# A change to a kernel

A Trainium2 kernel in raw Bass. Each change is traced through the code before it is run; then its result is given, and at the end why.

## The inputs

From the reference program:

~~~python
kernel_name = 'mk_seq_postln_d2_jaxref_r4_39dff5'
~~~

The reference program's inputs, by name, type and shape:

~~~text
L0_attn_x: float32 [2, 2048, 256]
L0_attn_wq: float32 [256, 256]
L0_attn_wk: float32 [64, 256]
L0_attn_wv: float32 [64, 256]
L0_attn_wo: float32 [256, 256]
L0_ffn_router_w: float32 [256, 8]
L0_ffn_router_b: float32 [8]
L0_ffn_w_c_fc: float32 [8, 256, 1024]
L0_ffn_b_c_fc: float32 [8, 1, 1024]
L0_ffn_w_gate: float32 [8, 256, 1024]
L0_ffn_b_gate: float32 [8, 1, 1024]
L0_ffn_w_c_proj: float32 [8, 1024, 256]
L0_ffn_b_c_proj: float32 [8, 1, 256]
L1_attn_wq: float32 [256, 256]
L1_attn_w_down: float32 [256, 128]
L1_attn_wk_up: float32 [128, 256]
L1_attn_wv_up: float32 [128, 256]
L1_attn_wo: float32 [256, 256]
L1_ffn_wqkv: float32 [2, 256, 1536]
L1_ffn_q_scale: float32 [2, 64]
L1_ffn_k_scale: float32 [2, 64]
L1_ffn_wo: float32 [2, 512, 256]
L1_ffn_ln_g: float32 [2, 256]
L1_ffn_ln_b: float32 [2, 256]
L1_ffn_w1: float32 [2, 256, 1364]
L1_ffn_b1: float32 [2, 1364]
L1_ffn_w2: float32 [2, 682, 256]
L1_ffn_b2: float32 [2, 256]
~~~

## The kernel

This version passes the check below. Parts that the changes do not touch are left out, as marked.

~~~python
from contextlib import ExitStack
import numpy as np
import concourse.bass as bass
from concourse import mybir
F32 = mybir.dt.float32
F32R = mybir.dt.float32r
BF16 = mybir.dt.bfloat16
U32 = mybir.dt.uint32
ALU = mybir.AluOpType
ACT = mybir.ActivationFunctionType
AX = mybir.AxisListType.X
ds = bass.ds
P = 128
B, S, D = 2, 2048, 256
# ... lines 15 to 17 left out
CH = 512
CPB = S // CH
SUB = CH // P
NH, HD = 16, 16
GRP = 4
NG = NH // GRP
NIT = B * NG
NKV = 4
VW = 2 * HD
PAGE = 64
# ... lines 28 to 48 left out
def wait_apart(eng, semaphore, value, fence):
    eng.wait_ge(semaphore, value + 1)
    eng.sem_inc(fence, 1)
def layer0_projections(nc, sem, xT, wqT, wkT, wvT, qh, ql, kh, kl, vs):
    NKD = NKV * HD
    STORES = 2 * KC + 2 + SUB
    with ExitStack() as ctx:
        sb = lambda n, s, t: ctx.enter_context(nc.sbuf_tensor("A_" + n, s, t))
# ... lines 57 to 75 left out
        def _(pool):
            for w, src in ((wq, wqT), (wk, wkT), (wv, wvT)):
                pool.dma_start(w[:], src.rearrange("(kc p) n -> p kc n", p=P)).then_inc(w_in, 16)
# ... lines 79 to 134 left out
        def _(sp):
            with sp.Fori(0, B) as b:
                with sp.Fori(0, CPB // 2) as pair:
                    for u in range(2):
                        n = b * CPB + pair * 2 + u
                        col = pair * (2 * CH) + u * CH
                        sp.wait_ge(lo_done, n + 2)
                        for m in range(KC):
                            for dst, src in ((qh, qhi), (ql, qlo)):
                                sp.dma_start(dst[ds(b * D + m * P, P), ds(col, CH)], src[:, u, m].bitcast(F32)).then_inc(stored[u], 16)
                        for dst, src in ((kh, khi), (kl, klo)):
                            sp.dma_start(dst[ds(b * NKD, NKD), ds(col, CH)], src[:, u].bitcast(F32)).then_inc(stored[u], 16)
                        vs_v = vs.rearrange("(bb g t) e -> bb t g e", bb=B, g=NG)
                        for s in range(SUB):
                            sp.dma_start(vs_v[ds(b, 1), ds(col + s * P, P)].rearrange("o t g e -> (o t) g e"),
                                         v[:, u, s]).then_inc(stored[u], 16)
            for u in range(2):
                sp.wait_ge(stored[u], 16 * STORES * (TOK // CH // 2) + 1)
def attention(nc, sem, tag, nk, page, qh, ql, kh, kl, vs, mask_qk, ident_bf, ident, ot):
    R = 3 * HD
    PAR = GRP // 2
# ... lines 156 to 161 stand in the diff
    pieces = []
    for qb in range(NQ):
        full, rest = divmod((qb + 1) * P, CH)
        for kc in range(full + (rest > CH // 2)):
            pieces += [(qb, kc, min(CH, (qb + 1) * P - kc * CH), [h]) for h in range(GRP)]
        if 0 < rest <= CH // 2:
            pieces += [(qb, full, rest, [u, u + 2]) for u in range(2)]
    NP = len(pieces)
    steps = [(qc, kb) for qc in range(NC4) for kb in range(SUB * (qc + 1))]
    NS = len(steps)
    closes = [max(j for j, pc in enumerate(pieces) if pc[0] // SUB == c) for c in range(NC4)]
# ... lines 173 to 179 stand in the diff
    NE = len(ring)
    slots, taken = [], 0
    for kind, _, _ in ring:
        slots.append(taken % RING)
        taken += kind != "fold"
    cut = [NE * (t + AHEAD) // NS for t in range(NS + 1)]
    def exists(k, e):
        return not isinstance(k, int) or 0 <= k - ring[e][2] < NIT
    def spread(i, t):
        return [(i + e // NE, e % NE) for e in range(cut[t], cut[t + 1]) if exists(i + e // NE, e % NE)]
    opening = [(0, e) for e in range(cut[0]) if exists(0, e)]
    with ExitStack() as ctx:
        sb = lambda n, s, t: ctx.enter_context(nc.sbuf_tensor(tag + n, s, t))
# ... lines 193 to 199 stand in the diff
        m = sb("m", [P, P], F32R)
# ... lines 201 to 212 stand in the diff
        mt_done, mr_done, m_in = sem(tag + "mt_done"), sem(tag + "mr_done"), sem(tag + "m_in")
        fence = sem(tag + "fence")
        s_done, pv_done = sem(tag + "s_done"), sem(tag + "pv_done")
        e_done = [sem(f"{tag}e_done{i}") for i in range(2)]
        cleared = sem(tag + "cleared")
        o_done, o_out = sem(tag + "o_done"), [sem(f"{tag}o_out{i}") for i in range(2)]
        sem.start()
        block = ctx.enter_context(nc.Block())
# ... lines 221 to 227 stand in the diff
                for u in range(2):
                    body(pair * 2 + u + 1, 1 - u, pair + 1)
            body(NIT - 1, (NIT - 1) % 2, NIT // 2)
        def static(i, n):
# ... lines 232 to 239 stand in the diff
                k_rows = lambda a, u: (a[ds(i * HD, HD), :].unsqueeze(1) if nk == 1 else
                                       a[ds(i * (GRP * HD), GRP * HD), :].rearrange("(a b e) t -> b e a t", b=2, e=HD)[u])
                for u in range(2):
                    for r, (a, c) in enumerate(((qh, kh), (ql, kh), (qh, kl))):
                        rows = slice(64 * u + r * HD, 64 * u + (r + 1) * HD)
                        pool.dma_start(qs[s][rows].bitcast(F32), q_rows(a)[u]).then_inc(q_in[s], 16)
                        pool.dma_start(ks[s][rows].bitcast(F32), k_rows(c, u)).then_inc(q_in[s], 16)
                pool.dma_start(v[s][:], vs[ds(i * S, S), :].rearrange("(kb p) (h e) -> p kb h e", p=P, e=VW)
                               ).then_inc(q_in[s], 16)
            def clear(i, t):
                qc, kb = steps[t]
                off = (kb - SUB * qc) * P
# ... lines 252 to 263 stand in the diff
            for s in range(2):
                for u in range(2):
                    pool.dma_start(ks[s][64 * u + R:64 * u + R + 2].bitcast(F32).rearrange("r a (c t) -> r (a c) t", t=CH),
                                   one[:].unsqueeze(1).to_broadcast([2, NA * NC4, CH])).then_inc(c_in, 16)
            load(1, 1)
            def split(k, e, clears):
                kind, c, late = ring[e]
                if kind != "fold":
                    return
                if clears is not None:
                    wait_apart(pool, cleared, clears, fence)
                wait_apart(pool, folded, (k - late) * NC4 + c + 1, fence)
                wait_apart(pool, mt_done, (k - late) * NC4 + c, fence)
                parts = m[:, 0:2 * GRP * SUB].rearrange("p (b r n) -> p r b n", b=2, r=2)
                whole = mfold[:].rearrange("p b a j -> p b (a j)")
                pool.tensor_copy(parts[:, 0], whole).then_inc(m_hi, 1)
# ... lines 280 to 284 left out
            def body(i, s, half):
                for t, (qc, kb) in enumerate(steps):
                    if kb >= SUB * qc:
                        clear(i, t)
                    if t == SUB and not isinstance(i, int):
                        wait_apart(pool, pv_done, i * NS, fence)
                        load(i + 1, 1 - s)
                    for k, e in spread(i, t):
# ... lines 293 to 295 left out
        def _(sp):
            def m_row(k, e, s):
# ... lines 298 to 300 left out
                for u in range(2):
                    sp.dma_start(qs[s][64 * u + R:64 * u + R + 2, c].bitcast(F32).rearrange("r a (j t) -> r (a j) t", t=P),
                                 mrow[u * GRP * SUB:(u + 1) * GRP * SUB]).then_inc(m_in, 16)
# ... lines 304 to 306 left out
            for k, e in opening:
                if ring[e][0] == "turn":
                    m_row(k, e, 0)
            def body(i, s, half):
                for t, (qc, kb) in enumerate(steps):
                    for e in range(cut[t], cut[t + 1]):
                        if ring[e % NE][0] == "turn" and exists(i + e // NE, e % NE):
                            m_row(i + e // NE, e % NE, (s + e // NE) % 2)
                    if kb == 0:
                        if qc:
                            out(i, qc - 1)
                        elif not static(i, 0):
                            out(i - 1, NC4 - 1)
            all_iterations(sp, body)
            out(NIT - 1, NC4 - 1)
            for c in range(2):
                sp.wait_ge(o_out[c], 16 * (NC4 // 2 * NIT) + 1)
        @block.tensor
        def _(pe):
            def free(k, e):
                for back in range(1, 2 * NE):
                    g = e - back
                    kk, n = k + g // NE, g % NE
                    if ring[n][0] != "fold" and slots_at(g) == slots[e] and exists(kk, n):
# ... lines 331 to 333 left out
                kind, j, late = ring[n]
                if kind == "piece":
                    pe.wait_ge(max_done, kk * NP + j + 2)
                else:
                    pe.wait_ge(mr_done, (kk - late) * NC4 + j + 2)
            def slots_at(g):
                return slots[g % NE]
            def event(k, e, s):
                kind, j, late = ring[e]
                if kind == "fold":
                    return
                t = pm[slots[e]]
                free(k, e)
                if kind == "turn":
                    pe.wait_ge(m_all, (k - late) * NC4 + j + 2)
                    pe.transpose(t[:, 0:P], m[:].bitcast(F32), idf[:]).then_inc(mt_done, 1)
# ... lines 350 to 365 stand in the diff
                off = max(0, kb - SUB * qc) * P
                if kb >= SUB * qc:
                    pe.wait_ge(cleared, i * NQ + masked(t) + 2)
                for pr in range(2):
                    pe.wait_ge(e_done[pr], i * NS + t + 2)
                if kb == 0:
# ... lines 372 to 384 stand in the diff
                        for n in range(a, min(z, len(events))):
                            nxt, e = events[n]
# ... lines 387 to 411 stand in the diff
                kind, c, late = ring[e]
                if kind != "turn":
                    return
                act.wait_ge(mt_done, (k - late) * NC4 + c + 2)
                act.wait_ge(m_in, (k - late) * (NC4 * 32) + c * 32 + 1)
                act.activation(mrow[:], pm[slots[e]][0:2 * GRP * SUB, 0:P], ACT.Copy, scale=-1.0).then_inc(mr_done, 1)
            for k, e in opening:
                m_rows(k, e)
            def body(i, s, half):
                for t, (qc, kb) in enumerate(steps):
# ... lines 422 to 430 stand in the diff
            all_iterations(act, body)
        @block.vector
        def _(dve):
            def event(k, e):
# ... lines 435 to 445 stand in the diff
                    dve.tensor_reduce(mfold[:].rearrange("p b a j -> p (b a) j"),
                                      mpart[:, :, :, j * SUB:(j + 1) * SUB].rearrange("p b a q k -> p (b a) q k"),
                                      AX, ALU.max).then_inc(folded, 1)
            def copy_out(i, qc):
                dve.wait_ge(pv_done, i * NS + sum(SUB * (c + 1) for c in range(qc + 1)) + 1)
                if not (isinstance(i, int) and i == 0 and qc < 2):
# ... lines 452 to 470 stand in the diff
TOPK = 2
CAP = int(1.2 * TOPK * S // E_)
ROWS = B * CAP
class Chain:
    def __init__(self, eng, semaphore, per):
        self.eng, self.sem, self.per, self.n, self.base = eng, semaphore, per, 0, 0
    def start(self, i):
        self.base, self.n = i * self.per, 0
    def link(self, ins):
        self.n += 1
        ins.then_inc(self.sem, 1)
        self.eng.wait_ge(self.sem, self.base + self.n + 1)
    def end(self):
        assert self.n == self.per, self.n
def attention_output(nc, sem, tag, ot, woT, x_src, X, ident, router, xp, inverse):
    with ExitStack() as ctx:
        sb = lambda n, s, t: ctx.enter_context(nc.sbuf_tensor(tag + n, s, t))
# ... lines 488 to 600 left out
        def _(dve):
# ... lines 602 to 605 left out
            def body(n, b, pair, u):
                ch.start(n)
                dve.wait_ge(mm_done, n + 2)
                for k in range(2):
                    last = dve.tensor_tensor(y[:, 2 * k:2 * k + 2], pb[k][:].rearrange("p (s c) -> p s c", c=D),
                                             X[:, ds(n * SUB + 2 * k, 2), :], ALU.add)
# ... lines 612 to 633 left out
            def keep_logits(n):
                if router:
                    dve.wait_ge(lg_done, n + 2)
                    dve.tensor_tensor(router[2][:, ds(n * SUB, SUB), :],
                                      pb[4][:, 0:SUB * E_].rearrange("p (s e) -> p s e", e=E_),
                                      rb[:].unsqueeze(1).to_broadcast([P, SUB, E_]), ALU.add).then_inc(lg_kept, 1)
# ... lines 640 to 642 left out
        def _(sp):
            def body(n, b, pair, u):
                sp.wait_ge(c_ready, n + 1)
                for m in range(KC):
# ... lines 647 to 650 left out
                    sp.dma_start(den[:, u, m], inverse[ds(b * NH + m * (NH // KC), NH // KC), cols].unsqueeze(1)
                                 .to_broadcast([NH // KC, HD, CH])).then_inc(a_in[u], 16)
            heads = ot.rearrange("(g r) t -> g r t", r=VW)[:, HD]
            sp.dma_start(sums[:], heads.rearrange("g (q t) -> g q t", t=CH)).then_inc(sums_in, 16)
# ... lines 655 to 660 left out
def route(nc, sem, LG, tri, iota8, ones, slot_s, slot_g, prob):
# ... lines 662 to 664 left out
    with ExitStack() as ctx:
        sb = lambda n, s, t: ctx.enter_context(nc.sbuf_tensor("D_" + n, s, t))
# ... lines 667 to 685 left out
        c_in, dch, oh_done, cum_done = sem("D_c_in", 0), sem("D_dch"), sem("D_oh"), sem("D_cum")
# ... lines 687 to 690 left out
        def _(sp):
            for dst, src in ((trs, tri), (on, ones), (io, iota8)):
                sp.dma_start(dst[:], src).then_inc(c_in, 16)
        @block.tensor
        def _(pe):
            pe.wait_ge(c_in, 48)
# ... lines 697 to 705 left out
        def _(dve):
# ... lines 707 to 711 left out
            dve.wait_ge(c_in, 48)
# ... lines 713 to 722 left out
            for b in range(B):
                for k in range(NK):
                    last = dve.tensor_tensor(
                        oh[:, b, k], io[:].unsqueeze(1).to_broadcast([P, QT, E_]),
                        ixf[:, k, b * QT:(b + 1) * QT].unsqueeze(2).to_broadcast([P, QT, E_]), ALU.is_equal)
# ... lines 728 to 733 left out
            while step < SEQ:
                dve.tensor_copy(c[:, :, 0:step], a[:, :, 0:step])
                link(dve.tensor_tensor(c[:, :, step:SEQ], a[:, :, step:SEQ], a[:, :, 0:SEQ - step], ALU.add))
                a, c, step = c, a, step * 2
            link(dve.tensor_tensor(pos[:], pc[:].rearrange("p (b s e) -> p b s e", b=B, e=E_), a[:], ALU.add))
            link(dve.tensor_tensor(c[:], pos[:], oh[:].rearrange("p b k t e -> p b (k t) e"), ALU.mult))
            link(dve.tensor_reduce(pf[:].rearrange("p b k t -> p b (k t)"), c[:], AX, ALU.add))
            for b in range(B):
                for k in range(NK):
                    last = dve.tensor_scalar(base[:, b, k], ixf[:, k, b * QT:(b + 1) * QT], float(ROWS),
                                             float(b * CAP - 1), ALU.mult, ALU.add)
# ... lines 745 to 747 left out
            link(dve.tensor_tensor(of[:], of[:], pf[:], ALU.add))
            dve.tensor_tensor(slot_s[:], of[:], base[:], ALU.add)
            dve.tensor_tensor(slot_g[:], g[:], base[:], ALU.add)
            dve.wait_ge(e2_done, 2)
            link(dve.tensor_scalar(den[:], e2[:], 1.0, None, ALU.add))
# ... lines 753 to 757 left out
def experts(nc, sem, X, slot_s, ein, eout, wfc, bfc, wgate, bgate, wproj, bproj, ident):
# ... lines 759 to 765 left out
    with ExitStack() as ctx:
        sb = lambda n, s, t: ctx.enter_context(nc.sbuf_tensor("E_" + n, s, t))
# ... lines 768 to 786 left out
        c_in, sent = sem("E_c_in", 0), sem("E_sent", 0)
# ... lines 788 to 790 left out
        z_done, s_done, a_done, o_mm, o_done = sem("E_z"), sem("E_s"), sem("E_a"), sem("E_omm"), sem("E_od")
# ... lines 792 to 796 left out
        def _(pool):
            def load_weights(e, s):
                for dst, src, kc in ((wfg[:, 0], wfc, KC), (wfg[:, 1], wgate, KC), (wp[:], wproj, HT)):
                    pool.dma_start(dst, src[ds(e * kc * P, kc * P), :].rearrange("(k p) n -> p k n", p=P)
# ... lines 801 to 803 left out
                pool.dma_start(bp[:, s], bproj[ds(e, 1), :].to_broadcast([P, D])).then_inc(w_in[s], 16)
            def load_rows(e, s):
                rows = e * ROWS
                pool.dma_start(xin[:, s, 0:XT - 1], ein[ds(rows, (XT - 1) * P), :].rearrange("(t p) c -> p t c", p=P)
                               ).then_inc(x_in[s], 16)
                pool.dma_start(xin[0:LAST, s, XT - 1], ein[ds(rows + (XT - 1) * P, LAST), :]).then_inc(x_in[s], 16)
# ... lines 810 to 839 left out
        def _(pe):
            pe.wait_ge(c_in, 16)
            def turn(pair, s, c):
# ... lines 843 to 852 left out
            def body(pair, s, c, nxt):
# ... lines 854 to 856 left out
                for ht in range(HT):
# ... lines 858 to 860 left out
                    for i, bank in enumerate((pH, pG)):
                        for kc in range(KC):
                            for j, (pw, px) in enumerate(PARTS):
# ... lines 864 to 866 left out
                if nxt:
                    turn(*nxt)
# ... lines 869 to 872 left out
                for j in range(k):
                    r = min(P, ROWS - (t + j) * P)
                    for ht in range(HT):
                        for i, (pa, pw) in enumerate(PARTS):
# ... lines 877 to 880 left out
            every(pe, turn, body)
        @block.scalar
        def _(act):
# ... lines 884 to 890 left out
            def silu(q, ht, w):
# ... lines 892 to 894 left out
                act.activation(sl[:, ht % 2, 0:w], z[:, ht % 2, 0:w], ACT.Silu).then_inc(s_done, 1)
            def body(pair, s, c, nxt):
                q, w = number(pair, s, c), width(*chunks[c])
                if c == 0:
                    act.wait_ge(w_in[s], pair * (16 * W_LOADS) + 16 * W_LOADS)
                    act.wait_ge(hg_done, q * HT + 1)
                    for g in range(WG):
                        cols = slice(g * WC, (g + 1) * WC)
                        act.activation(wfg_p[0][:, :, :, cols], wfg[:, :, :, cols], ACT.Copy).then_inc(whi_done, 1)
                for ht in range(HT):
# ... lines 905 to 911 left out
                    if c == 0 and ht < WG:
                        part = slice(ht * (HT // WG), (ht + 1) * (HT // WG))
# ... lines 914 to 919 left out
        def _(dve):
            for s in (z_done, a_done, s_done):
# ... lines 922 to 929 left out
            def low(q, ht, w):
                dve.wait_ge(s_done, q * HT + ht + 4)
                dve.tensor_tensor(a[1][:, ht, 0:w], sl[:, ht % 2, 0:w], a[0][:, ht, 0:w].bitcast(F32), ALU.subtract
                                  ).then_inc(a_done, 1)
            def body(pair, s, c, nxt):
                q, (t, k) = number(pair, s, c), chunks[c]
                e, w = pair * 2 + s, width(t, k)
                if c == 0:
                    for g in range(WG):
                        cols = slice(g * WC, (g + 1) * WC)
# ... lines 940 to 942 left out
                for ht in range(HT):
                    dve.wait_ge(hs_done, q * HT + ht + 2)
                    dve.wait_ge(s_done, q * HT + ht + 2)
                    dve.scalar_tensor_tensor(z[:, ht % 2, 0:w], pG[ht % 2][:, 0:w], bg[:, s, ht:ht + 1],
                                             hs[:, ht % 2, 0:w], ALU.add, ALU.mult).then_inc(z_done, 1)
                    if ht:
                        low(q, ht - 1, w)
                    if c == 0 and ht < WG:
                        part = slice(ht * (HT // WG), (ht + 1) * (HT // WG))
# ... lines 952 to 959 left out
                for j in range(k):
                    r = min(P, ROWS - (t + j) * P)
                    last = dve.tensor_tensor(ob[0:r, j], pO[j // 2][0:r, j % 2 * D:(j % 2 + 1) * D], bp[0:r, s], ALU.add)
# ... lines 963 to 965 left out
        def _(sp):
            sp.dma_start(idf[:], ident).then_inc(c_in, 16)
            with sp.Fori(0, E_) as e:
                for c, (t, k) in enumerate(chunks):
                    w = width(t, k)
                    sp.wait_ge(o_done, e * NCH + c + 2)
                    rows = e * ROWS + t * P
                    whole = k if w == k * P else k - 1
                    sp.dma_start(eout[ds(rows, whole * P), :].rearrange("(t p) c -> p t c", p=P), ob[:, 0:whole]
                                 ).then_inc(o_out, 16)
                    if whole < k:
                        sp.dma_start(eout[ds(rows + whole * P, LAST), :], ob[0:LAST, whole]).then_inc(o_out, 16)
            sp.wait_ge(o_out, 16 * (NCH + 1) * E_ + 1)
def combine_and_project(nc, sem, X, eout, slot_g, prob, cos, sin, wq, wqs, wdown, wk, wks, wv, ident,
# ... lines 980 to 984 left out
    with ExitStack() as ctx:
        sb = lambda n, s, t: ctx.enter_context(nc.sbuf_tensor("F_" + n, s, t))
# ... lines 987 to 997 left out
        wt = {n: sb("w" + n, [P, KC, D], F32) for n in ("q", "qs")}
        wd = sb("wd", [P, KC, LAT], F32)
        wkt = {n: sb("w" + n, [LAT, D], F32) for n in ("k", "ks", "v")}
# ... lines 1001 to 1009 left out
        c_in, got, eps_set = sem("F_c_in", 0), [sem(f"F_got{b}", 0) for b in range(B)], sem("F_eps")
# ... lines 1011 to 1039 left out
        def _(pe):
            pe.wait_ge(c_in, 16 * 9)
            def turn(n):
# ... lines 1043 to 1048 left out
            def body(n, b, c, nxt):
# ... lines 1050 to 1054 left out
                for j in range(RJ):
# ... lines 1056 to 1059 left out
                    for i, name in enumerate(("q", "qs") if j < KC else ("k", "ks")):
# ... lines 1061 to 1068 left out
                if nxt is not None:
                    turn(nxt)
# ... lines 1071 to 1074 left out
            skewed(pe, turn, body)
# ... lines 1076 to 1112 left out
        def _(dve):
            ch, cj = Chain(dve, nch, 2 * SUB + 2 + SUB - 1), Chain(dve, jch, RJ)
            dve.wait_ge(c_in, 16 * 9)
            dve.sem_inc(r_read, 2)
            def first(n):
# ... lines 1118 to 1120 left out
                for s in range(SUB):
                    tile = n * SUB + s
                    t0 = Y[:, ds(tile, 1), 0, :].rearrange("p o c -> p (o c)")
                    ch.link(dve.scalar_tensor_tensor(y[:, s], t0, prob[:, 0, ds(tile, 1)],
                                                     X[:, ds(tile, 1), :].rearrange("p o c -> p (o c)"),
                                                     ALU.mult, ALU.add))
                for s in range(SUB):
                    tile = n * SUB + s
                    t0 = Y[:, ds(tile, 1), 1, :].rearrange("p o c -> p (o c)")
                    ch.link(dve.scalar_tensor_tensor(y[:, s], t0, prob[:, 1, ds(tile, 1)], y[:, s],
                                                     ALU.mult, ALU.add))
# ... lines 1132 to 1149 left out
            def body(n, b, c, nxt):
# ... lines 1151 to 1153 left out
                for j in range(RJ):
# ... lines 1155 to 1160 left out
                    dve.tensor_tensor(r[:, j % 2], t1[:], t2[:], ALU.add).then_inc(r_done, 1)
# ... lines 1162 to 1169 left out
        def _(sp):
            sp.dma_start(idf[:], ident).then_inc(c_in, 16)
            for n, src in (("q", wq), ("qs", wqs)):
                sp.dma_start(wt[n][:], src.rearrange("(kc p) n -> p kc n", p=P)).then_inc(c_in, 16)
            sp.dma_start(wd[:], wdown.rearrange("(kc p) n -> p kc n", p=P)).then_inc(c_in, 16)
            for n, src in (("k", wk), ("ks", wks), ("v", wv)):
                sp.dma_start(wkt[n][:], src).then_inc(c_in, 16)
            sp.dma_start(co[:], cos).then_inc(c_in, 16)
            sp.dma_start(si[:], sin).then_inc(c_in, 16)
            vs_v = vs.rearrange("(bb g t) e -> bb t g e", bb=B, g=NG)
            def body(n, b, c):
                sp.wait_ge(lo_done, n + 2)
                for j in range(RJ):
                    for dst, src in (((qh, hi), (ql, lo)) if j < KC else ((kh, hi), (kl, lo))):
                        sp.dma_start(dst[ds(b * D + j % KC * P, P), ds(c * CH, CH)], src[:, j].bitcast(F32)
# ... lines 1185 to 1191 left out
LH, LD = 8, 64
INNER = LH * LD
WIN = S // P
# ... lines 1195 to 1198 left out
PADS = S + 1
# ... lines 1200 to 1206 left out
def local_projections(nc, sem, tag, xp, wqkv, tab, scales, ident, qT, kT, ve):
# ... lines 1208 to 1210 left out
    with ExitStack() as ctx:
        sb = lambda n, s, t: ctx.enter_context(nc.sbuf_tensor(tag + n, s, t))
# ... lines 1213 to 1221 left out
        R = sb("R", [P, 2, WIN, LD], F32)
# ... lines 1223 to 1236 left out
        c_in, h_in, v_set = sem(tag + "c_in", 0), [sem(f"{tag}h_in{u}", 0) for u in range(2)], sem(tag + "vs")
# ... lines 1238 to 1246 left out
        def skewed(eng, first, mul, turn):
            M = WIN // 2
            with eng.Fori(0, B) as b:
# ... lines 1250 to 1252 left out
                with eng.Fori(0, M - 2) as m:
                    for u in range(2):
                        mul(b, m * 2 + u + 2, m + 1, u, (b, m * 2 + u + 3, m + 1 + u, 1 - u))
                        turn(b, m * 2 + u, m, u)
# ... lines 1257 to 1265 left out
        def _(sp):
            sp.dma_start(w[:], wqkv.rearrange("(kc p) n -> p kc n", p=P)).then_inc(c_in, 16)
            sp.dma_start(tb[:], tab.rearrange("(k w p) d -> p k w d", p=P, w=WIN)).then_inc(c_in, 16)
            sp.dma_start(sc[:].rearrange("p k d -> p (k d)"), scales.to_broadcast([P, 2 * LD])).then_inc(c_in, 16)
            sp.dma_start(idf[:], ident).then_inc(c_in, 16)
# ... lines 1271 to 1281 left out
            def turn(b, w_, m, u):
# ... lines 1283 to 1291 left out
        def _(pe):
            for s in (t_done, v_mm, qt_done):
                pe.sem_inc(s, 1)
            pe.wait_ge(c_in, 64)
# ... lines 1296 to 1318 left out
            def turn(b, w_, m, u):
# ... lines 1320 to 1329 left out
        def _(act):
            act.wait_ge(v_set, 2)
            act.wait_ge(c_in, 64)
# ... lines 1333 to 1351 left out
            def turn(b, w_, m, u):
# ... lines 1353 to 1368 left out
        def _(dve):
            dve.wait_ge(c_in, 64)
# ... lines 1371 to 1387 left out
            def rotate(b, w_, u):
# ... lines 1389 to 1395 left out
                dve.tensor_tensor(t1[:, u], t1[:, u], t2[:, u], ALU.add).then_inc(r_done, 1)
# ... lines 1397 to 1399 left out
            def mul(b, w_, m, u, nxt):
# ... lines 1401 to 1411 left out
                dve.tensor_tensor(qn[:, u].rearrange("p j h e -> p (j h) e"),
                                  pqk[u][:].rearrange("p j (h e) -> p (j h) e", e=LD),
                                  rn[:, u].unsqueeze(2).to_broadcast([P, NB, LD]), ALU.mult).then_inc(qn_done, 1)
            def turn(b, w_, m, u):
# ... lines 1416 to 1418 left out
def local_attention(nc, sem, tag, qT, kT, ve, wo, masks, ident_bf, ident, X, xp):
# ... lines 1420 to 1422 left out
    with ExitStack() as ctx:
        sb = lambda n, s, t: ctx.enter_context(nc.sbuf_tensor(tag + n, s, t))
# ... lines 1425 to 1427 left out
        pr = sb("pr", [P, 2, LH, 2 * P], F32)
# ... lines 1429 to 1437 left out
        idb = sb("idb", [P, P], BF16)
# ... lines 1439 to 1443 left out
        c_in = sem(tag + "c_in", 0)
        in_, v_in = [sem(f"{tag}in{u}", 0) for u in range(2)], [sem(f"{tag}vin{u}", 0) for u in range(2)]
        s_done, m_done, nm_done = [sem(f"{tag}s{j}") for j in range(2)], sem(tag + "m"), sem(tag + "nm")
        e_done, r_done, p_done = [sem(f"{tag}e{j}") for j in range(2)], sem(tag + "r"), [sem(f"{tag}p{j}") for j in range(2)]
# ... lines 1448 to 1467 left out
        def _(pool):
            for dst, src in ((w[:], wo.rearrange("(g p) n -> p g n", p=P)), (idb[:], ident_bf), (idf[:], ident),
                             (mk[:], masks.rearrange("(w p) k -> p w k", p=P))):
                pool.dma_start(dst, src).then_inc(c_in, 16)
# ... lines 1472 to 1494 left out
        def _(sp):
            def body(n, b, win, m, u):
                sp.wait_ge(s_done[1], n + 1)
# ... lines 1498 to 1506 left out
        def _(pe):
            pe.sem_inc(o_mm, 1)
            pe.sem_inc(s_done[1], 1)
            pe.wait_ge(c_in, 64)
            def scores(n, u, m):
                pe.wait_ge(in_[u], m * 32 + 32)
                for j in range(2):
                    pe.wait_ge(e_done[j], n + 1)
# ... lines 1515 to 1521 left out
                    last.then_inc(s_done[j], 1)
            def turn(r, n, u):
# ... lines 1524 to 1530 left out
            def weigh(r, n, u):
                pe.wait_ge(te_done[r % 2], n * 2 + r // 2 + 2)
                for s in range(2):
                    for i in range(2):
                        h = 2 * r + i
                        last = pe.matmul(pO[LD * i:LD * (i + 1), r * P:(r + 1) * P], v[:, u, s, h * VE:h * VE + LD],
                                         pT[:, r, i, s], start=s == 0, stop=s == 1, skip_group_check=True)
                return last
# ... lines 1539 to 1559 left out
        def _(act):
            def exps(n, u, j):
# ... lines 1562 to 1565 left out
                last.then_inc(e_done[j], 1)
# ... lines 1567 to 1586 left out
        def _(dve):
            def maxima(n, u):
                for j in range(2):
                    dve.wait_ge(s_done[j], n + j + 2)
                    dve.tensor_reduce(half(mx[:, u], j), half(pS, j), AX, ALU.max).then_inc(m_done, 1)
                    dve.wait_ge(m_done, n * 2 + j + 2)
                    dve.tensor_scalar(half(nm[:, u], j), half(mx[:, u], j), -8.0, None, ALU.mult).then_inc(nm_done, 1)
            def invert(n, u, j):
                dve.wait_ge(e_done[j], n + 2)
# ... lines 1596 to 1625 left out
def gated_unit(nc, sem, tag, xp, lng, lnb, w1, b1a, b1g, w2, b2, ident, X, xp_out, xp_first, out):
    NCK = TOK // CH
    final = out is not None
    with ExitStack() as ctx:
        sb = lambda n, s, t: ctx.enter_context(nc.sbuf_tensor(tag + n, s, t))
# ... lines 1631 to 1663 left out
        c_in, h_in = sem(tag + "c_in", 0), [sem(f"{tag}h_in{u}", 0) for u in range(2)]
# ... lines 1665 to 1689 left out
        def rows(j):
            return P if j < FT - 1 else FLAST
        @block.gpsimd
        def _(pool):
            pool.memset(eps[:], EPS).then_inc(eps_set, 1)
            for dst, src in ((W1[:], w1.rearrange("(kc p) n -> p kc n", p=P)),
# ... lines 1696 to 1698 left out
                pool.dma_start(dst, src).then_inc(c_in, 16)
# ... lines 1700 to 1712 left out
        def _(pe):
            pe.wait_ge(c_in, 16 * NC_IN)
            pe.wait_ge(w_lo, 2)
            def turn(n):
# ... lines 1717 to 1747 left out
        def _(act):
            act.wait_ge(c_in, 16 * NC_IN)
# ... lines 1750 to 1796 left out
        def _(dve):
            NL, OL = 2, (4 if final else 0)
            cn, co = Chain(dve, dch, NL), Chain(dve, och, OL)
            dve.wait_ge(c_in, 16 * NC_IN)
# ... lines 1801 to 1841 left out
            def body(n, m, u, nxt):
                for j in range(FT):
# ... lines 1844 to 1847 left out
                    dve.scalar_tensor_tensor(hidf[0:r, j % 2], pA[j % 2][0:r, :], ba[0:r, j:j + 1], gl[0:r, j % 2],
                                             ALU.add, ALU.mult).then_inc(hid_done, 1)
# ... lines 1850 to 1884 left out
                else:
                    dve.wait_ge(xc, n + 1)
                    dve.tensor_tensor(y2[:, u], y[:], X[:, ds(n * SUB, SUB), :], ALU.add).then_inc(x_done, 1)
# ... lines 1888 to 1892 left out
        def _(sp):
            def body(n, b, c, m, u):
                sp.wait_ge(x_done, n + 2)
                if final:
                    dst = out[ds(n * CH, CH), :]
                else:
                    dst = xp_out[ds(b * PADS + c * CH + 1, CH), :]
                sp.dma_start(dst.rearrange("(s p) c -> p s c", p=P), y2[:, u]).then_inc(x_out[u], 16)
# ... lines 1901 to 1931 left out
def build(nc, d, out):
    with ExitStack() as ctx:
        sem = Semaphores(nc)
# ... lines 1935 to 1937 left out
        X = keep("X", [P, NT, D])
# ... lines 1939 to 1952 left out
        attention(nc, sem, "B_", 1, 1, qh, ql, kh, kl, vs, d["causal"], d["ident_bf"], d["ident"], ot)
# ... lines 1954 to 1965 left out
        attention(nc, sem, "G_", GRP, PAGE, qh1, ql1, kh1, kl1, vs1, d["paged"], d["ident_bf"], d["ident"],
                  ot)
        attention_output(nc, sem, "H_", ot, d["a1_wo"], None, X, d["ident"], None, xp[0], inverse)
        for l in range(2):
# ... lines 1970 to 1972 left out
            local_attention(nc, sem, f"J{l}_", lqT, lkT, lve, d[f"l{l}_wo"], d["windows"], d["ident_bf"], d["ident"],
# ... lines 1974 to 1977 left out
def shape_constants():
# ... lines 1979 to 1984 left out
    page = i // PAGE
# ... lines 1986 to 1991 left out
    before = np.where(i[None, :] < i[:, None], NEG, 0.0)
# ... lines 1993 to 2052 left out
~~~

## The check

Each version is built for the chip and then run in the instruction-level simulator with its race detector on. The run must end, and the outputs must be finite and agree with the reference within bounds. A version can fail by a data race, a semaphore race, a deadlock, NaN or inf, wrong values, a read of memory that it has not written, or a refusal by the build. The simulator fills memory that was never written with NaN and refuses most reads of bytes that still belong to an earlier tile. The race detector takes semaphore waits and drains, with what follows from them, as order. Queue order serves between TensorE's matmuls and transposes, except in the row-tile case below; on another engine it does not order a compute instruction's write after an earlier compute instruction's read, whatever the distance. It also counts as data races, when nothing orders them, two engines on one PSUM bank and 32-partition quadrant, reads included; two matmuls from different row tiles of one tiling mode into one bank and quadrant; and two Pool instructions in which different Q7 cores both read or both write the same 16 partitions, the cores being counted from each operand's start partition. A wait on an engine's compute instruction covers its earlier compute instructions. Most reads of SBUF or PSUM bytes last written under another tensor's name are refused, padding included.

## Change 1, to the kernel above

~~~diff
--- before.py
+++ after.py
@@ -156,6 +156,8 @@
     NA = max(1, nk // 2)
     RING = 3
     AHEAD = 22
+    DEEP = 4
+    FIRST = 4
     NQ = S // P
     NC4 = S // CH
     SC = 1.0 / HD ** 0.5
@@ -173,7 +175,7 @@
     ring = []
     for j in range(NP):
         ring.append(("piece", j, 0))
-        for behind, kind in ((1, "fold"), (4, "turn")):
+        for behind, kind in ((1, "fold"), (12, "turn")):
             for c in range(NC4):
                 if (closes[c] + behind) % NP == j:
                     ring.append((kind, c, (closes[c] + behind) // NP))
@@ -193,7 +195,7 @@
         qs = [sb(f"qs{i}", [P, NC4, PAR, CH], F32R) for i in range(2)]
         ks = [sb(f"ks{i}", [P, NA, S], F32R) for i in range(2)]
         v = [sb(f"v{i}", [P, NQ, nk, VW], F32) for i in range(2)]
-        p = sb("p", [P, 2, GRP, CH], F32)
+        p = sb("p", [P, DEEP, GRP, CH], F32)
         o = sb("o", [P, 2, CH], F32)
         mpart = sb("mpart", [P, 2, PAR, NQ, NC4], F32)
         mfold = sb("mfold", [P, 2, PAR, SUB], F32)
@@ -201,12 +203,13 @@
         mrow = sb("mrow", [2 * GRP * SUB, P], F32)
         one = sb("one", [2, CH], F32)
         mqk = sb("mqk", [P, P], BF16)
-        idb = sb("idb", [P, P], BF16)
+        far = sb("far", [P, CH], F32)
         idf = sb("idf", [P, P], F32)
         psc = ctx.enter_context(nc.psum_tensor(tag + "psc", [P, GRP, CH], F32))
         po = ctx.enter_context(nc.psum_tensor(tag + "po", [P, CH], F32))
         pm = [ctx.enter_context(nc.psum_tensor(f"{tag}pm{i}", [P, CH], F32)) for i in range(RING)]
         c_in, ready = sem(tag + "c_in", 0), sem(tag + "ready")
+        m_mask, far_set, apart = sem(tag + "m_mask", 0), sem(tag + "far_set"), sem(tag + "apart")
         q_in = [sem(f"{tag}q_in{i}", 0) for i in range(2)]
         s_max, max_done = sem(tag + "s_max"), sem(tag + "max_done")
         folded, m_hi, m_all = sem(tag + "folded"), sem(tag + "m_hi"), sem(tag + "m_all")
@@ -221,7 +224,7 @@
         def masked(t):
             return sum(kb >= SUB * qc for qc, kb in steps[:t])
         LOADS = 2 * 6 + 1
-        CONSTS = 3 + 4
+        CONSTS = 1 + 4
         def all_iterations(eng, body):
             body(0, 0, 0)
             with eng.Fori(0, NIT // 2 - 1) as pair:
@@ -232,8 +235,7 @@
             return isinstance(i, int) and i == n
         @block.gpsimd
         def _(pool):
-            for dst, src in ((mqk, mask_qk), (idb, ident_bf)):
-                pool.dma_start(dst[:], src).then_inc(c_in, 16)
+            pool.dma_start(mqk[:], mask_qk).then_inc(m_mask, 16)
             pool.dma_start(idf[:], ident).then_inc(c_in, 16)
             def load(i, s):
                 q_rows = lambda a: a[ds(i * (GRP * HD), GRP * HD), :].rearrange("(a b e) (c t) -> b e c a t", b=2, e=HD, t=CH)
@@ -252,12 +254,12 @@
                 for pr in range(2):
                     wait_apart(pool, e_done[pr], i * NS + t + 1, fence)
                 if page == 1:
-                    tile = p[:, t % 2, :, off:off + P]
+                    tile = p[:, t % DEEP, :, off:off + P]
                     pool.affine_select(out=tile, in_=tile, pattern=[[0, GRP], [1, P]], compare_op=ALU.is_ge,
                                        fill=0.0, base=0, channel_multiplier=-1).then_inc(cleared, 1)
                 else:
                     for k in range(page, P, page):
-                        last = pool.memset(p[k:k + page, t % 2, :, off:off + k], 0.0)
+                        last = pool.memset(p[k:k + page, t % DEEP, :, off:off + k], 0.0)
                     last.then_inc(cleared, 1)
             load(0, 0)
             pool.wait_ge(ready, 2)
@@ -350,16 +352,11 @@
                     return
                 qb, kc, w, heads = pieces[j]
                 c = len(heads)
-                diag = kc * CH + w == (qb + 1) * P
-                if diag:
-                    pe.matmul(t[:, 0:c * w].rearrange("p (h k) -> p h k", k=w)[:, :, w - P:w], idb[:],
-                              mqk[:].unsqueeze(1).to_broadcast([P, c, P]), start=True, stop=False, skip_group_check=True)
                 for n, h in enumerate(heads):
                     rows = slice(64 * (h % 2), 64 * (h % 2) + R)
                     last = pe.matmul(t[:, n * w:(n + 1) * w],
                                      qs[s][rows, qb // SUB, h // 2, qb % SUB * P:(qb % SUB + 1) * P],
-                                     ks[s][rows, h // 2 % NA, kc * CH:kc * CH + w], start=not diag, stop=True,
-                                     skip_group_check=diag)
+                                     ks[s][rows, h // 2 % NA, kc * CH:kc * CH + w], start=True, stop=True)
                 last.then_inc(s_max, 1)
             def weigh(i, s, t):
                 qc, kb = steps[t]
@@ -372,13 +369,22 @@
                     pe.wait_ge(o_done, i * NC4 + qc + 1)
                 for h in range(GRP):
                     last = pe.matmul(po[VW * h:VW * (h + 1), off:CH], v[s][:, kb, h % nk],
-                                     p[:, t % 2, h, off:CH], start=kb == 0, stop=kb == SUB * (qc + 1) - 1,
+                                     p[:, t % DEEP, h, off:CH], start=kb == 0, stop=kb == SUB * (qc + 1) - 1,
                                      skip_group_check=True)
                 last.then_inc(pv_done, 1)
+            def score(i, s, t, pr):
+                qc, kb = steps[t]
+                off = max(0, kb - SUB * qc) * P
+                pe.wait_ge(e_done[pr], i * NS + t + 1)
+                for h in (2 * pr, 2 * pr + 1):
+                    rows = slice(64 * (h % 2), 64 * (h % 2) + R + 2)
+                    last = pe.matmul(psc[:, h, off:CH], ks[s][rows, h // 2 % NA, kb * P:(kb + 1) * P],
+                                     qs[s][rows, qc, h // 2, off:CH], start=True, stop=True)
+                last.then_inc(s_done, 1)
             def body(i, s, half):
-                for t, (qc, kb) in enumerate(steps):
-                    off = max(0, kb - SUB * qc) * P
-                    events = [(e // NE, e % NE) for e in range(cut[t], cut[t + 1]) if exists(i + e // NE, e % NE)]
+                for t in range(0, NS, 2):
+                    qc, kb = steps[t]
+                    events = [(e // NE, e % NE) for e in range(cut[t], cut[t + 2]) if exists(i + e // NE, e % NE)]
                     if kb == 0:
                         pe.wait_ge(m_in, (i * NC4 + qc + 1) * 32 + 1)
                     def some(a, z):
@@ -387,25 +393,22 @@
                             if nxt and e == 0:
                                 pe.wait_ge(q_in[1 - s], half * (16 * LOADS) + 16 * LOADS)
                             event(i + nxt, e, (s + nxt) % 2)
-                    for pr in range(2):
-                        pe.wait_ge(e_done[pr], i * NS + t + 1)
-                        for h in (2 * pr, 2 * pr + 1):
-                            rows = slice(64 * (h % 2), 64 * (h % 2) + R + 2)
-                            score = pe.matmul(psc[:, h, off:CH], ks[s][rows, h // 2 % NA, kb * P:(kb + 1) * P],
-                                              qs[s][rows, qc, h // 2, off:CH], start=True, stop=True)
-                        score.then_inc(s_done, 1)
-                        some(pr, pr + 1)
-                    if t:
-                        weigh(i, s, t - 1)
-                    elif not static(i, 0):
-                        weigh(i - 1, 1 - s, NS - 1)
-                    some(2, len(events))
+                    for n in range(FIRST):
+                        score(i, s, t + n // 2, n % 2)
+                        some(n, n + 1)
+                    for back in (2, 1):
+                        if t:
+                            weigh(i, s, t - back)
+                        elif not static(i, 0):
+                            weigh(i - 1, 1 - s, NS - back)
+                    some(FIRST, len(events))
             pe.wait_ge(c_in, 16 * CONSTS)
             pe.wait_ge(q_in[0], 16 * LOADS)
             for k, e in opening:
                 event(k, e, 0)
             all_iterations(pe, body)
-            weigh(NIT - 1, (NIT - 1) % 2, NS - 1)
+            for back in (2, 1):
+                weigh(NIT - 1, (NIT - 1) % 2, NS - back)
         @block.scalar
         def _(act):
             def m_rows(k, e):
@@ -422,9 +425,9 @@
                     off = max(0, kb - SUB * qc) * P
                     for pr in range(2):
                         act.wait_ge(s_done, (i * NS + t) * 2 + pr + 2)
-                        if not static(i, 0) or t >= 2:
-                            act.wait_ge(pv_done, i * NS + t)
-                        act.activation(p[:, t % 2, 2 * pr:2 * pr + 2, off:CH], psc[:, 2 * pr:2 * pr + 2, off:CH],
+                        if not static(i, 0) or t >= DEEP:
+                            act.wait_ge(pv_done, i * NS + t + 2 - DEEP)
+                        act.activation(p[:, t % DEEP, 2 * pr:2 * pr + 2, off:CH], psc[:, 2 * pr:2 * pr + 2, off:CH],
                                        ACT.Exp, scale=SC).then_inc(e_done[pr], 1)
                     for k, e in spread(i, t):
                         m_rows(k, e)
@@ -435,11 +438,20 @@
                 kind, j, late = ring[e]
                 if kind == "piece":
                     qb, kc, w, heads = pieces[j]
-                    dve.wait_ge(s_max, k * NP + j + 2)
-                    a = heads[0] // 2
-                    dve.tensor_reduce(mpart[:, heads[0] % 2, a:a + len(heads), qb, kc],
-                                      pm[slots[e]][:, 0:len(heads) * w].rearrange("p (h k) -> p h k", k=w),
-                                      AX, ALU.max).then_inc(max_done, 1)
+                    diag = kc * CH + w == (qb + 1) * P
+                    if diag:
+                        wait_apart(dve, s_max, k * NP + j + 1, apart)
+                    else:
+                        dve.wait_ge(s_max, k * NP + j + 2)
+                    if diag:
+                        for x, head in enumerate(heads):
+                            last = dve.tensor_tensor_reduce(pm[slots[e]][:, x * w:(x + 1) * w], pm[slots[e]][:, x * w:(x + 1) * w], far[:, CH - w:CH],
+                                                            1.0, -3e38, ALU.add, ALU.max,
+                                                            mpart[:, head % 2, head // 2, qb, kc:kc + 1])
+                        last.then_inc(max_done, 1)
+                    else:
+                        dve.tensor_reduce(mpart[:, heads[0] % 2, heads[0] // 2, qb, kc:kc + 1], pm[slots[e]][:, 0:w],
+                                          AX, ALU.max).then_inc(max_done, 1)
                 elif kind == "fold":
                     dve.wait_ge(max_done, (k - late) * NP + closes[j] + 2)
                     dve.wait_ge(m_all, (k - late) * NC4 + j + 1)
@@ -452,19 +464,28 @@
                     dve.wait_ge(o_out[qc % 2], i * (NC4 // 2 * 16) + qc // 2 * 16 + 1)
                 dve.tensor_copy(o[:, qc % 2], po[:]).then_inc(o_done, 1)
             dve.memset(mpart[:], -3e38)
+            dve.memset(far[:], 0.0).then_inc(far_set, 1)
+            dve.wait_ge(far_set, 2)
+            dve.wait_ge(m_mask, 16)
+            dve.tensor_copy(far[:, CH - P:CH], mqk[:]).then_inc(far_set, 1)
+            dve.wait_ge(far_set, 3)
             dve.memset(m[:].bitcast(F32), 0.0)
             dve.memset(one[:], 1.0).then_inc(ready, 1)
             for k, e in opening:
                 event(k, e)
             def body(i, s, half):
-                for t, (qc, kb) in enumerate(steps):
-                    for k, e in spread(i, t):
+                for t in range(0, NS, 2):
+                    qc, kb = steps[t]
+                    events = spread(i, t) + spread(i, t + 1)
+                    for k, e in events[:FIRST]:
                         event(k, e)
                     if kb == 0:
                         if qc:
                             copy_out(i, qc - 1)
                         elif not static(i, 0):
                             copy_out(i - 1, NC4 - 1)
+                    for k, e in events[FIRST:]:
+                        event(k, e)
             all_iterations(dve, body)
             copy_out(NIT - 1, NC4 - 1)
 E_, HID_E = 8, 1024
~~~

### Trace

1. Hunks in order.
   - Constants `DEEP = 4`, `FIRST = 4`.
   - Ring: `turn` moves from 4 to 12 pieces behind its close.
   - `p` goes from 2 to 4 slots; `idb` goes; `far` [128, 512] fp32 is new; semaphores `m_mask` (base 0), `far_set`, `apart`.
   - `CONSTS` 7 to 5; `mqk` loads onto `m_mask`.
   - Pool `clear` indexes `t % DEEP`.
   - PE: the mask matmul into `pm` is removed; `score` is factored out; steps run in pairs, four scores and then two weighs.
   - ACT: slot index and `pv_done` value.
   - DVE: diagonal pieces use `tensor_tensor_reduce` in place in `pm`; `far` setup; paired events around `copy_out`.

2. Counts. NQ=16, NC4=4, NIT=8. Pieces per four query blocks are 12, 28, 44, 60, so NP=144 and `closes`=[11,39,83,143]. NE=152, NS=4+8+12+16=40. `cut[t]` = floor(3.8(t+22)): cut[0]=83, cut[18]=152, cut[40]=235=83+152. The pair loop reaches `cut[t + 2]` at t=38, which is index 40 and exists. Chunk starts are t=0, 4, 12, 24, all even, so no pair straddles a `kb == 0`.

3. Ring positions: fold3(late) e1, turn3(late) e13, fold0 e15, turn0 e27, fold1 e45, turn1 e57, fold2 e91, turn2 e103. Does a later turn miss its score? Turn0 and turn1 of iteration 0 are in the opening (0..82). Turn2 (103) falls in step 5, needed at 12. Turn3 (165) falls in step 21, needed at 24. The next iteration's turn0 (179) is in step 25 and turn1 (209) in step 33, needed after step 40. All precede PE's `m_in` wait.

4. `m` is single. The next fold waits `mt_done` for the previous turn: turn0 27 < fold1 45; 57 < 91; 103 < 153; turn3 165 < fold0 167. The tightest gap keeps the order. `mrow` is guarded by `act.wait_ge(m_in, ...)`; turn3 in step 21 and turn0 in step 25 have SP's row DMA of step 21 between them.

5. `p` slots. Base 1, so after weigh x `pv_done` is i*40+x+2. ACT waits `i * NS + t + 2 - DEEP`, which means weigh t-4 done. That is the last reader of slot t%4, and 40 is divisible by 4, so slots continue across iterations. At t=0 of iteration 1 the value is 38, weigh 36 of iteration 0. Only iteration 0 with t<4 skips it, when the slots are fresh. Pool's clear of t-4 precedes weigh t-4 through `cleared`.

6. Can the pairing deadlock? Pair T issues score T, T+1, then weigh T-2, T-1. Score T+1 needs exp T, which needs weigh T-4. Exp T+1 needs weigh T-3. Both weighs ran in pair T-2. At T=0 of a later iteration, exp 1 needs weigh 37, done in pair 38. At T=2, exp 2 needs weigh 38, done in pair 0. At the end the two trailing weighs 38 and 39 close the count. No wait points forward.

7. Events against scores. PE's `events` and DVE's `spread(i, t) + spread(i, t + 1)` filter alike, so FIRST=4 cuts the same items. DVE handles four, then `copy_out`, which needs weigh T-1; PE issues that weigh after its own four. The remaining events follow on both. `copy_out` precedes weigh T's `o_done` wait in pair T+2.

8. ACT blocks in `m_rows` after exp t. Turn3 is index 6 of pair 20, a late event after both weighs. The next user of its slot lies in pair 22, and that user's `mr_done` wait needs only exp 21 and the transpose. Turn2 is index 5 of pair 4; turn0 index 5 of pair 24; turn1 index 4 of pair 32. Each follows the pair's fourth score, so ACT can always reach its row copy.

9. Pool. Fold2 (91) is in step 2, fold0 in step 22, fold1 in step 30, fold3 (153) in step 18. Each precedes its turn by about three steps, and the split needs exps no later than T-2 when PE waits `m_all` in pair T. `load(i + 1, 1 - s)` at t=4 needs weigh 39 of iteration i-1, issued in pair 0. Its `v`, `qs` and `ks` readers are earlier PE work, so the overwrite is ordered. PE's `q_in` check at `e == 0` falls in pair 18.

10. Constants. `c_in` receives `idf` (16) and four `ks` loads (64), 80 = 16*5. `far`: memset raises `far_set` 1 to 2, wait 2; `m_mask` 16; the copy raises it to 3, wait 3. Every byte of `far` is therefore written before the opening reads, and the wait also covers the earlier `mpart` memset. Removing `idb` leaves no printed user.

11. Mask arithmetic. The removed matmul gave identity-transposed times `mqk`, that is `mqk` on the last 128 key columns. `far[:, CH - w:CH]` for w=128, 256, 384, 512 ends in those same 128 columns and is zero before them. Non-diagonal pieces are full chunks with one head and w=512, so `pm[...][:, 0:w]` to one `mpart` column is complete. Two-head pieces [u, u+2] write `mpart[:, u, 0]` and `[:, u, 1]`, matching the earlier slice.

12. Operand legality. `tensor_tensor_reduce` has one PSUM tensor input and one SBUF input; the Trainium skill allows VectorE at most one PSUM tensor input and 4-byte writes to PSUM, and all are fp32. Start partitions are 0. The builder's argument order and accumulator handling are not shown; the call reads as out, in0, in1, scale, initial value, two ops, accumulator.

13. Does the new PSUM write race? DVE waits `s_max` through `wait_apart(dve, s_max, k * NP + j + 1, apart)`, the same threshold as the plain branch. The previous use of that bank was released to PE through `max_done` or `mr_done` before PE wrote, so older reads are ordered too. The two heads touch disjoint columns. PE reuse waits `max_done`, raised on the last head. `apart` has no printed waiter, so its increments cannot satisfy a printed wait wrongly.

14. `mpart` reuse: a fold's read is followed by Pool's `folded` wait, `m_all`, the PE turn, and later `s_max`. Fold3 at 153 and turn3 at 165 precede the next chunk-3 writes near 252. The fold reads after `max_done` covers the closing piece.

15. PE pieces now use `start=True, stop=True` throughout. Two heads in one bank share rows 64*u and disjoint columns; nothing accumulates, so clearing the bits is harmless. `psc` keeps one head per bank, guarded by `e_done`.

16. Space. `p` gains 16 KiB and `far` 2 KiB. The larger attention is about 32+32+16+32+4+2 KiB plus small items, with `X` at 32 KiB: near 155 KiB of about 208. Other kept tensors are left out. PSUM stays 4+1+3 = 8 banks.

17. Weighing. No certain fault appears. The riskiest new access is the in-place PSUM write by `tensor_tensor_reduce`, closed by its `s_max` wait and the `max_done` wait in `free`. What remains is builder handling of that instruction. The forecast is a pass.

Verdict before the run: it passes the check (chance of passing: 77 in 100).

### Result

The version passed the check. It also gave the right result on a Trainium2 chip.

## Why change 1 passed

A near version failed with a data race:

~~~text
RaceCondition: Single-core race (core 0)
WRITE(B_seen) without proper synchronization with prior op WRITE(B_seen) which is DVE instruction #32, but this WRITE is only synchronized with DVE instructions through #31.
Prior Instruction I-7305 : DVE TENSOR_TENSOR_REDUCE_ADD_MAX out=[dt.float32@B_seen_set:[[512, 128], [1, 128]], dt.float32@B_mpart_set:[[256, 128], [1, 1]]] in=[dt.float32@B_pm0_set:[[512, 128], [1, 128]], dt.float32@B_far_set+384:[[512, 128], [1, 128]], -300000000000000000000000000000000000000, 1] isa_opcode=174 verify=True op_name=TENSOR_TENSOR_REDUCE_ADD_MAX rd1_en=True subdim=0 shape=CustomDveShape.TTSS imm2=0.0 row=1 perf_max=0 stateful=False 
[cut]
~~~

From that version to this one:

~~~diff
--- before.py
+++ after.py
@@ -205,5 +205,4 @@
         mqk = sb("mqk", [P, P], BF16)
         far = sb("far", [P, CH], F32)
-        seen = sb("seen", [P, CH], F32)
         idf = sb("idf", [P, P], F32)
         psc = ctx.enter_context(nc.psum_tensor(tag + "psc", [P, GRP, CH], F32))
@@ -447,5 +446,5 @@
                     if diag:
                         for x, head in enumerate(heads):
-                            last = dve.tensor_tensor_reduce(seen[:, 0:w], pm[slots[e]][:, x * w:(x + 1) * w], far[:, CH - w:CH],
+                            last = dve.tensor_tensor_reduce(pm[slots[e]][:, x * w:(x + 1) * w], pm[slots[e]][:, x * w:(x + 1) * w], far[:, CH - w:CH],
                                                             1.0, -3e38, ALU.add, ALU.max,
                                                             mpart[:, head % 2, head // 2, qb, kc:kc + 1])
~~~

The weak spot is the elementwise output that `tensor_tensor_reduce` must write besides its maximum. For a two-head diagonal piece the loop issues two such instructions with no wait between them. This version sends each result back onto its own input, `pm[slots[e]][:, x * w:(x + 1) * w]`, so the heads touch disjoint columns and no DVE order is needed. Before the bank's next use, PE waits on `max_done`, raised by the last head, and `wait_apart(dve, s_max, k * NP + j + 1, apart)` orders DVE behind PE's new scores.

The near version wrote `seen[:, 0:w]` for both heads: the same bytes twice. Its message names a WRITE(B_seen) against an earlier WRITE(B_seen), DVE instruction #32, synchronised only through #31. The printed prior reads `B_pm0_set` from its first 128 columns, so it is a first head with w=128. The later write is cut off; likely it is the second head. The deciding rule, from the stated check and the message, is that DVE queue order does not order overlapping writes. The Trainium skill states that the DVE drain gives no safe read-after-write.

The trace in hindsight. The forecast was right. Step 13 decided it: "The two heads touch disjoint columns", with the `s_max` and `max_done` waits. It did not ask what a shared output would do, which the near version shows.

Step 14 is false in "the next chunk-3 writes near 252": piece 84 stands at ring index 84+6=90, so the first such write is at 152+90=242. Its order still holds, since 165 precedes 242.

Step 8's "Turn3 is index 6 of pair 20" fails in the last iteration: `exists` drops the pieces of k=8, so turn3 is that pair's only event, index 0, issued after the first score. No later event then reuses its slot, so the conclusion holds.

Recounted and right: NP=144, NE=152, the ring positions, the cuts, the slot waits, and 80 on `c_in`.

Step 12 rested on unprinted builder handling of `tensor_tensor_reduce`, step 13 on left-out lines of `free`, and step 16 on unseen kept tensors. The pass settles all three for the simulator; the chip's right result was reported separately.

To carry over. When a Vector reduction gains a mandatory elementwise output, check where consecutive instructions write it: a shared scratch is a write-write race without a wait or an explicit drain between them, while disjoint in-place columns need only the existing waits around the bank.
